# A change to a kernel

A Trainium2 kernel in raw Bass. Each change is traced through the code before it is run; then its result is given, and at the end why.

## The inputs

The reference program's inputs, by name, type and shape:

~~~text
x: float32 [128, 64, 1024]
cond_128: float32 [128, 128]
fside_S_0: float32 [64]
L0_cond_W0: float32 [128, 128]
L0_cond_b0: float32 [128]
L0_cond_W1: float32 [128, 128]
L0_cond_b1: float32 [128]
L0_cond_W2: float32 [128, 8]
L0_cond_b2: float32 [8]
L0_cond_weight: float32 [8, 64, 64, 1]
L0_cond_bias_k: float32 [8, 64]
L0_attn_w_qkv: float32 [1536, 1024]
L0_attn_b_qkv: float32 [1536]
L0_attn_w_o: float32 [1024, 512]
L0_attn_b_o: float32 [1024]
L0_cond2_weight: float32 [64, 16, 9]
L0_cond2_c_weight: float32 [64, 128]
L0_ffn_kernel: bool [1024, 1024]
L0_ffn_scale: float32 []
~~~

## The kernel

This version passes the check below. Parts that the changes do not touch are left out, as marked.

~~~python
from contextlib import ExitStack
import numpy as np
import concourse.bass as bass
from concourse import mybir
F32 = mybir.dt.float32
F32R = mybir.dt.float32r
BF16 = mybir.dt.bfloat16
U8 = mybir.dt.uint8
ALU = mybir.AluOpType
ACT = mybir.ActivationFunctionType
AX = mybir.AxisListType
# ... lines 12 to 17 stand in the diff
HP = HEADS // 2
QKV = 3 * PART
EXPERTS = 8
TAPS, PAD = 9, 4
GROUPS = 4
GC = SEQ // GROUPS
PH = P // GC
NJ = HID // PH
# ... lines 26 to 36 stand in the diff
    with eng.Fori(loop_from // 2, loop_to // 2) as r:
        step(r, 0)
        step(r, 1)
    for s in range(loop_to, last + 1):
        step(s // 2, s % 2)
def build(nc, x, cond, fside, w0, b0, w1, b1, w2, b2, experts, bias_k,
          w_qkv, b_qkv, w_o, b_o, conv_w, ctx_w, ffn_k, ffn_scale, out):
# ... lines 44 to 51 left out
    with ExitStack() as whole:
        def sb(name, shape, dt=F32):
            return whole.enter_context(nc.sbuf_tensor(name, shape, dt))
        ident = sb("ident", [P, P])
        with ExitStack() as setup:
            setup_tiles = setup_tensors(nc, setup)
        late = Late()
        late.wo_rows = sb("wo_rows", [P, PH, PART])
        late.kernel_u8 = sb("kernel_u8", [P, PH, HID], U8)
        late.conv_rows = sb("conv_rows", [SEQ, GC, TAPS])
# ... lines 62 to 68 stand in the diff
        late.wo_hi = sb("wo_hi", [P, HP, HID], F32R)
        late.wo_lo = sb("wo_lo", [P, HP, HID], F32R)
        late.bands = sb("bands", [P, 2, GROUPS, P])
        late.vals = sb("vals_in", [P, 2, HP, P])
        late.x_sb = sb("x_res", [P, 2, HID])
        attend(nc, x_rows, cond, fside, w0, b0, w1, b1, w2, b2, experts, bias_k, ctx_w, w_qkv, b_qkv,
               w_o, b_o, conv_w, ffn_k, ffn_scale, ident, setup_tiles, late, w_hi, w_lo, exp_d, mix_d, aggb_d, convb_d, vals_d)
        feed_forward(nc, x_rows, ident, late, convb_d, vals_d, x1_d, out_rows)
class Late:
    pass
class Setup:
    pass
# ... lines 81 to 87 stand in the diff
KS = PARTS * PARTS * EXPERTS
OG = P // EXPERTS
MIXES = SEQ * SEQ // BANK
def setup_tensors(nc, stack):
    def sb(name, shape, dt=F32):
        return stack.enter_context(nc.sbuf_tensor(name, shape, dt))
# ... lines 94 to 129 left out
def attend(nc, x_rows, cond, fside, w0, b0, w1, b1, w2, b2, experts, bias_k, ctx_w, w_qkv, b_qkv,
           w_o, b_o, conv_w, ffn_k, ffn_scale, ident, st, late, w_hi, w_lo, exp_d, mix_d, aggb_d, convb_d, vals_d):
    with ExitStack() as ctx:
        def sb(name, shape, dt=F32):
            return ctx.enter_context(nc.sbuf_tensor(name, shape, dt))
        def bank(name):
            return ctx.enter_context(nc.psum_tensor(name, [P, BANK], F32))
        def sem(name):
            return ctx.enter_context(nc.semaphore(name))
# ... lines 139 to 154 stand in the diff
        row_sum = sb("row_sum", [P, HEADS])
        row_inv = sb("row_inv", [P, HEADS])
        probs = sb("probs", [P, HEADS, P])
        probs_t = sb("probs_t", [P, HEADS, P])
        vals = sb("vals", [P, 2, HP, P])
# ... lines 160 to 178 stand in the diff
        rows_in = [sem(f"rows_in{n}") for n in range(WB)]
        zeroed, consts, masks = sem("zeroed"), sem("consts"), sem("masks")
        chain_pe, chain_act, chain_dve = sem("chain_pe"), sem("chain_act"), sem("chain_dve")
        mix_acc, mix_out = sem("mix_acc"), [sem("mix_out0"), sem("mix_out1")]
        mix_stored = [sem(f"mix_stored{n}") for n in range(MIX_SLOTS)]
        biases_stored, late_in = sem("biases_stored"), sem("late_in")
        attn_first = sem("attn_first")
# ... lines 186 to 197 stand in the diff
            gate(0)
            for f in range(FT):
# ... lines 200 to 205 left out
        def wt_out(w, n):
            f, half = n // 2, n % 2
            return w[:, 4 * half:4 * half + 4, f * P:(f + 1) * P]
        with nc.Block() as block:
# ... lines 210 to 216 stand in the diff
                        sp.dma_start(late.x_sb[:, n, :], x_rows[n]).then_inc(attn_first, 16)
                def load_tile(f):
# ... lines 219 to 221 left out
                def load_small(*loads):
                    for dst, src, done in loads:
                        sp.dma_start(dst, src).then_inc(done, 16)
# ... lines 225 to 228 left out
                def load_late():
                    sp.wait_ge(wt_acc, 2 * FT)
                    for dst, src in ((late.wo_rows[:, :, :], w_o.rearrange("(j p) n -> j p n", p=PH)),
# ... lines 232 to 235 left out
                        sp.dma_start(dst, src).then_inc(late_in, 16)
                def load_x(t, r, c):
                    if live(t - 2):
                        sp.wait_ge(y_added, 2 * (t - 1))
                    sp.dma_start(x_sb[:, c, :], x_rows[t]).then_inc(inputs_in[c], 16)
                def load_mix(t, r, c):
                    for b in range(2):
                        half = slice(SEQ * b, SEQ * b + SEQ)
                        sp.dma_start(mix_sb[half, c, half], mix_pairs[t, half, :]).then_inc(inputs_in[c], 16)
                    sp.dma_start(aggb_sb[:, c, :], aggb_d[t].to_broadcast([P, P])).then_inc(inputs_in[c], 16)
                def store(t, r, c):
# ... lines 247 to 262 stand in the diff
                           (st.w0[:, :], w0, w0_in),
                           (st.b0[:, :], b0.rearrange("(p a) -> p a", a=1), w0_in))
                load_tile(0)
                load_small((st.w1[:, :], w1, w1_in),
                           (st.b1[:, :], b1.rearrange("(p a) -> p a", a=1), w1_in),
                           (st.w2[:, :], w2, w2_in),
                           (st.b2[:, :], b2.rearrange("(a k) -> a k", a=1).to_broadcast([BATCH, EXPERTS]), w2_in))
# ... lines 270 to 283 left out
                for n in range(0, MIXES, 2):
                    store_mixed(n)
                    store_mixed(n + 1)
                    if n == 2:
# ... lines 288 to 290 left out
                        load_x(0, 0, 0)
                    if n < 4:
                        load_tile(8 + n // 2)
                sp.wait_ge(cleared, 3)
                sp.wait_ge(biases_stored, 32)
# ... lines 296 to 305 stand in the diff
                for c in range(2):
                    sp.wait_ge(vals_stored[c], 16 * (PAIRS // 2))
            @block.gpsimd
            def _(pool):
                nc.gpsimd.memset(ident[:, :], 0.0).then_inc(zeroed, 1)
                nc.gpsimd.memset(st.tri[:, :], 1.0).then_inc(zeroed, 1)
                pool.wait_ge(zeroed, 2)
                nc.gpsimd.affine_select(out=ident[:, :], in_=ident[:, :], compare_op=ALU.not_equal, fill=1.0,
# ... lines 314 to 319 left out
                def add_masked(t, r, c):
                    pool.wait_ge(scores_cut, t + 1)
# ... lines 322 to 338 stand in the diff
            def _(act):
                def gate(k):
                    if k == 1:
                        act.wait_ge(chain_pe, 2)
                        nc.scalar.activation(st.h1[:, :], qkv_ps[1][:, 0:BATCH], ACT.Gelu,
                                             bias=st.b0[:, 0:1]).then_inc(chain_act, 1)
                    if k == 2:
                        act.wait_ge(chain_pe, 3)
                        nc.scalar.activation(st.h2[:, :], qkv_ps[0][:, 0:BATCH], ACT.Gelu,
# ... lines 348 to 352 left out
                    if mixes_at(k) is not None:
# ... lines 354 to 357 left out
                        nc.scalar.activation(st.mix[:, n % MIX_SLOTS, :], mix_ps[0][:, :], ACT.Copy).then_inc(mix_out[0], 1)
                def tile_high(f):
                    for n in (2 * f, 2 * f + 1):
                        act.wait_ge(wt_acc, n + 1)
                        nc.scalar.activation(wt_out(w_hi, n), wt_ps[n % 4][:, :].rearrange("p (q f) -> p q f", q=4),
                                             ACT.Copy).then_inc(wt_hi, 1)
                def values_out(t, r, c):
# ... lines 365 to 391 stand in the diff
                    for b in range(2):
                        act.wait_ge(probs_turned, 2 * t + b + 1)
                        nc.scalar.activation(probs_t[:, 4 * b:4 * b + 4, :],
                                             y_ps[b][:, :].rearrange("p (a n) -> p a n", a=4),
                                             ACT.Copy).then_inc(probs_t_out, 1)
                def wo_high_part(*phases):
# ... lines 398 to 428 stand in the diff
                dve.wait_ge(consts, 2)
                for b in range(2):
                    rows = slice(SEQ * b, SEQ * b + SEQ)
                    last = nc.vector.tensor_copy(mask[rows, :], st.tri[rows, rows])
                last.then_inc(masks, 1)
                dve.wait_ge(masks, 1)
                nc.vector.tensor_scalar(masked[:, :], mask[:, :], -MASKED, MASKED, ALU.mult, ALU.add).then_inc(masks, 1)
                def gate(k):
                    if k == 0:
                        dve.wait_ge(chain_pe, 1)
                        nc.vector.tensor_copy(st.cond_t[:, :], qkv_ps[0][:, 0:BATCH]).then_inc(chain_dve, 1)
# ... lines 440 to 477 left out
                    if k == 4:
                        dve.wait_ge(chain_pe, 5)
                        nc.vector.tensor_copy(st.att_parts_t[:, :], qkv_ps[0][0:KS, 0:BATCH]).then_inc(chain_dve, 1)
                        nc.vector.tensor_copy(st.att_t[:, :], qkv_ps[0][0:EXPERTS, P:P + BATCH]).then_inc(chain_dve, 1)
                        nc.vector.tensor_copy(st.ctxw_t[:, :], qkv_ps[0][:, 2 * P:2 * P + SEQ]).then_inc(chain_dve, 1)
                    if k == 6:
                        dve.wait_ge(chain_pe, 7)
                        nc.vector.tensor_copy(st.aggb[:, :], qkv_ps[1][:, 0:SEQ]).then_inc(chain_dve, 1)
                        nc.vector.tensor_tensor(st.convb[:, :], qkv_ps[0][:, 0:SEQ], st.fside[:, :],
                                                ALU.add).then_inc(chain_dve, 1)
# ... lines 488 to 493 left out
                def tile_low(f):
                    for n in (2 * f, 2 * f + 1):
# ... lines 496 to 543 stand in the diff
                    nc.vector.reciprocal(row_inv[:, :], row_sum[:, :]).then_inc(inverted, 1)
                def normalise(t, r, c):
                    dve.wait_ge(inverted, t + 1)
                    if live(t - 1):
                        dve.wait_ge(probs_turned, 2 * t)
                    for b in range(2):
                        half = slice(SEQ * b, SEQ * b + SEQ)
                        for parity in range(2):
                            heads = slice(HP * parity, HP * parity + HP)
                            last = nc.vector.tensor_tensor(
                                probs[half, :, half].rearrange("p (a e) f -> p e a f", e=2)[:, parity],
                                exps[half, heads, :],
                                row_inv[half, heads].unsqueeze(2).to_broadcast([SEQ, HP, SEQ]), ALU.mult)
                    last.then_inc(probs_ready, 1)
                def add_bias(t, r, c):
                    for b in range(2):
                        chunks = slice(4 * b, 4 * b + 4)
                        dve.wait_ge(y_acc, 2 * t + b + 1)
                        if live(t - 1):
                            dve.wait_ge(y_low, 2 * t + b - 1)
                        nc.vector.tensor_tensor(y_sum[:, chunks, :], y_ps[b][:, :].rearrange("p (a n) -> p a n", a=4),
# ... lines 565 to 582 stand in the diff
                dve.wait_ge(pad_zero, 1)
# ... lines 584 to 590 stand in the diff
                    if k == 0:
                        pe.wait_ge(cond_in, 16)
                        pe.transpose(qkv_ps[0][:, 0:BATCH], st.cond[:, :], ident[:, :]).then_inc(chain_pe, 1)
                    if k == 1:
                        pe.wait_ge(w0_in, 32)
                        pe.wait_ge(chain_dve, 1)
                        pe.matmul(qkv_ps[1][:, 0:BATCH], st.w0[:, :], st.cond_t[:, :], start=True, stop=True).then_inc(chain_pe, 1)
                    if k == 2:
                        pe.wait_ge(w1_in, 32)
                        pe.wait_ge(chain_act, 1)
                        pe.matmul(qkv_ps[0][:, 0:BATCH], st.w1[:, :], st.h1[:, :], start=True, stop=True).then_inc(chain_pe, 1)
                    if k == 3:
                        pe.wait_ge(w2_in, 32)
                        pe.wait_ge(chain_act, 2)
                        pe.matmul(qkv_ps[1][:, 0:EXPERTS], st.h2[:, :], st.w2[:, :], start=True, stop=True).then_inc(chain_pe, 1)
# ... lines 606 to 626 left out
                def turn_tile(f):
                    pe.wait_ge(rows_in[f % WB], 16 * (f // WB + 1))
                    for n in (2 * f, 2 * f + 1):
                        if n >= 4:
                            pe.wait_ge(wt_lo, n - 3)
                        for q in range(4):
                            h = 4 * (n % 2) + q
                            last = pe.transpose(wt_ps[n % 4][:, q * P:(q + 1) * P],
                                                w_rows[f % WB][:, h * P:(h + 1) * P], ident[:, :])
                        last.then_inc(wt_acc, 1)
                def mix_x(t, r, c):
                    if isinstance(t, int) and t == 0:
# ... lines 639 to 703 stand in the diff
                def turn_wo(*phases):
# ... lines 705 to 750 stand in the diff
        def sb(name, shape, dt=F32):
            return ctx.enter_context(nc.sbuf_tensor(name, shape, dt))
        def bank(name):
            return ctx.enter_context(nc.psum_tensor(name, [P, BANK], F32))
# ... lines 755 to 760 stand in the diff
        conv_ps = [bank("conv_ps0"), bank("conv_ps1")]
# ... lines 762 to 771 stand in the diff
        attn_in = [sem("attn_in0"), sem("attn_in1")]
        convb_in = [sem("convb_in0"), sem("convb_in1")]
        x1_stored = [sem("x1_stored0"), sem("x1_stored1")]
        win_in = [sem("win_in0"), sem("win_in1")]
        x1_in = [sem("x1_in0"), sem("x1_in1")]
        out_stored = [sem("out_stored0"), sem("out_stored1")]
        edges, signed = sem("edges"), sem("signed")
        vals_high, vals_low = sem("vals_high"), sem("vals_low")
        x_biased = sem("x_biased")
        out_acc, x1_ready = sem("out_acc"), sem("x1_ready")
        conv_acc, conv_added, conv_high, conv_low = sem("conv_acc"), sem("conv_added"), sem("conv_high"), sem("conv_low")
        ffn_acc, result_ready = sem("ffn_acc"), sem("result_ready")
        FIRST, LOOP, ENDS, LAST = -3, 2, PAIRS - 4, PAIRS - 1
        H4 = PH // 2
        with nc.Block() as block:
            @block.sync
            def _(sp):
# ... lines 789 to 830 left out
            def _(pool):
# ... lines 832 to 850 left out
            def _(act):
# ... lines 852 to 870 left out
            def _(dve):
# ... lines 872 to 897 left out
                def finish(t, r, c):
# ... lines 899 to 901 left out
                    for b in range(2):
                        cols = slice(b * BANK, (b + 1) * BANK)
# ... lines 904 to 920 left out
            def _(pe):
                def project(t, r, c):
                    pe.wait_ge(vals_low, t + 1)
                    for b in range(2):
# ... lines 925 to 927 left out
                        for a in range(HP):
                            for v, w in ((vals_hi, wo_hi), (vals_hi, wo_lo), (vals_lo, wo_hi)):
                                last = pe.matmul(out_ps[b][:, :], v[:, c, a, :], w[:, a, b * BANK:(b + 1) * BANK],
# ... lines 931 to 933 left out
                def convolve(t, r, c):
                    pe.wait_ge(win_in[c], 16 * PH * (r + 1))
                    for g in range(BG):
                        if g % 4 == 0 and live(t - 1):
                            pe.wait_ge(conv_added, 2 * t + g // 4 - 1)
                        for d in range(2):
                            last = pe.matmul(conv_ps[g // 4][:, (g % 4) * P:(g % 4 + 1) * P],
# ... lines 941 to 944 left out
                def feed(t, r, c):
# ... lines 946 to 948 left out
                    for b in range(2):
# ... lines 950 to 952 left out
                        for p in range(PH):
                            for m in (conv_hi, conv_lo):
                                last = pe.matmul(ffn_ps[b][:, :], m[:, c, p].rearrange("p g o -> p (g o)"), signs[:, p, b * BANK:(b + 1) * BANK],
# ... lines 956 to 986 left out
~~~

## The check

Each version is built for the chip and then run in the instruction-level simulator with its race detector on. The run must end, and the outputs must be finite and agree with the reference within bounds. A version can fail by a data race, a semaphore race, a deadlock, NaN or inf, wrong values, a read of memory that it has not written, or a refusal by the build. The simulator fills memory that was never written with NaN and refuses most reads of bytes that still belong to an earlier tile.

## Change 1, to the kernel above

~~~diff
--- before.py
+++ after.py
@@ -12,6 +12,7 @@
 P = 128
 BATCH, SEQ, HID = 128, 64, 1024
 PAIRS = BATCH // 2
+QUADS = PAIRS // 2
 HC = HID // P
 HEADS, HEAD = 8, 64
 PART = HEADS * HEAD
@@ -26,11 +27,13 @@
 BG = 2 * GROUPS
 BANK = 512
 MASKED = -10000.0
-def live(t):
-    return not isinstance(t, int) or 0 <= t < PAIRS
+def live(t, steps=PAIRS):
+    return not isinstance(t, int) or 0 <= t < steps
 def at(r, c, d):
     r2, c2 = r + (c + d) // 2, (c + d) % 2
     return 2 * r2 + c2, r2, c2
+def pair(q, e):
+    return 2 * q + e, q, e
 def run_steps(eng, step, first, loop_from, loop_to, last):
     for s in range(first, loop_from):
         step(s // 2, s % 2)
@@ -62,7 +65,7 @@
         late.bo = sb("bo_sb", [P, HID])
         late.scale = sb("scale_sb", [P, 1])
         late.conv_pad = sb("conv_pad", [SEQ, CK, GC])
-        late.x1_res = sb("x1_res", [P, 2, PH, NJ])
+        late.conv = sb("conv", [P, PH, BG, GC])
         with ExitStack() as weights:
             w_hi = weights.enter_context(nc.sbuf_tensor("w_hi", [P, HC, QKV], F32R))
             w_lo = weights.enter_context(nc.sbuf_tensor("w_lo", [P, HC, QKV], F32R))
@@ -81,7 +84,7 @@
 CK = 24
 FT = QKV // P
 WB = 7
-OWN = 2
+OWN = 1
 MIX_SLOTS = 4
 EARLY = 9
 PARTS = 3
@@ -139,16 +142,16 @@
         sb("weights_rest", [P, 2 * HC * QKV - (2 * HP * HID + 2 * GROUPS * P + 2 * HP * P + 2 * HID)])
         mask = sb("mask", [P, SEQ])
         masked = sb("masked", [P, SEQ])
-        bias_sb = sb("bias_sb", [P, QKV])
+        qk_bias = sb("qk_bias", [P, 2 * HP])
+        v_bias = sb("v_bias", [P, PART])
         x_sb = sb("x_sb", [P, 2, HID])
         mix_sb = sb("mix_sb", [P, 2, P])
         aggb_sb = sb("aggb_sb", [P, 2, P])
         y_sum = sb("y_sum", [P, HC, P])
-        y_hi = sb("y_hi", [P, 2, HC, P], F32R)
-        y_lo = sb("y_lo", [P, 2, HC, P], F32R)
-        qk = sb("qk", [P, 2, PART])
+        y_hi = sb("y_hi", [P, 2, HC, 2 * P], F32R)
+        y_lo = sb("y_lo", [P, 2, HC, 2 * P], F32R)
         v_sb = sb("v_sb", [P, 2, PART])
-        qk_t = sb("qk_t", [P, 2, HP, P])
+        qk_t = sb("qk_t", [P, 2 * HP, 2 * P])
         scores = sb("scores", [P, HEADS, SEQ])
         row_max = sb("row_max", [P, HEADS])
         exps = sb("exps", [P, HEADS, SEQ])
@@ -160,19 +163,18 @@
         qkv_ps = [bank("qkv_ps0"), bank("qkv_ps1")]
         y_ps = [bank("y_ps0"), bank("y_ps1")]
         score_ps = [bank("score_ps0"), bank("score_ps1")]
-        turn_ps = [bank("turn_ps0"), bank("turn_ps1")]
+        vals_ps = [bank("vals_ps0"), bank("vals_ps1")]
         inputs_in = [sem("inputs_in0"), sem("inputs_in1")]
         bias_in, cleared = sem("bias_in"), sem("cleared")
         y_acc, y_added, y_high, y_low = sem("y_acc"), sem("y_added"), sem("y_high"), sem("y_low")
         qkv_acc, qkv_out = sem("qkv_acc"), sem("qkv_out")
-        turned, qk_t_out = sem("turned"), sem("qk_t_out")
         scores_acc, scores_cut, scores_masked = sem("scores_acc"), sem("scores_cut"), sem("scores_masked")
         maxed, shifted, exped, summed, inverted = (sem("maxed"), sem("shifted"), sem("exped"), sem("summed"),
                                                    sem("inverted"))
         probs_ready, probs_turned, probs_t_out = sem("probs_ready"), sem("probs_turned"), sem("probs_t_out")
         vals_acc, vals_out = sem("vals_acc"), sem("vals_out")
         vals_stored = [sem("vals_stored0"), sem("vals_stored1")]
-        FIRST, LOOP, ENDS, LAST = -1, 4, PAIRS - 2, PAIRS + 1
+        FIRST, LOOP, ENDS, LAST = -1, 2, QUADS - 2, QUADS
         cond_in, w0_in, w1_in, w2_in, biases_in, experts_in = (sem("cond_in"), sem("w0_in"), sem("w1_in"), sem("w2_in"),
                                                                sem("biases_in"), sem("experts_in"))
         experts_split, parts_stored, parts_in = sem("experts_split"), sem("parts_stored"), sem("parts_in")
@@ -186,12 +188,13 @@
         wo_turned, wo_high, wo_low = sem("wo_turned"), sem("wo_high"), sem("wo_low")
         pad_zero, padded = sem("pad_zero"), sem("padded")
         bands_turned, bands_out = sem("bands_turned"), sem("bands_out")
-        wo_ps = [qkv_ps[0], qkv_ps[1], turn_ps[1]]
+        wo_ps = qkv_ps
         wt_acc, wt_hi, wt_lo = sem("wt_acc"), sem("wt_hi"), sem("wt_lo")
-        wt_ps = [score_ps[0], score_ps[1], turn_ps[0], turn_ps[1]]
+        wt_ps = score_ps + vals_ps
         mix_ps = [y_ps[0], y_ps[1]]
         w_rows = [st.w_rows[:, n, :] for n in range(OWN)] + [
-            probs_t[:, :, :].rearrange("p a n -> p (a n)"), qk[:, :, :].rearrange("p a n -> p (a n)"),
+            probs_t[:, :, :].rearrange("p a n -> p (a n)"), qk_t[:, 0:HP, :].rearrange("p a n -> p (a n)"),
+            qk_t[:, HP:2 * HP, :].rearrange("p a n -> p (a n)"),
             v_sb[:, :, :].rearrange("p a n -> p (a n)"), vals[:, :, :, :].rearrange("p s a n -> p (s a n)"),
             y_sum[:, :, :].rearrange("p a n -> p (a n)")]
         def run_setup(gate, tile, step):
@@ -210,7 +213,7 @@
             @block.sync
             def _(sp):
                 def load_first_attention():
-                    sp.wait_ge(qkv_acc, 3 * PAIRS)
+                    sp.wait_ge(qkv_acc, 6 * QUADS)
                     for n in range(2):
                         sp.wait_ge(vals_stored[n], 16)
                         sp.dma_start(late.vals[:, n, :, :].rearrange("p a n -> p (a n)"), vals_d[n]).then_inc(attn_first, 16)
@@ -247,16 +250,17 @@
                     sp.wait_ge(vals_out, t + 1)
                     sp.dma_start(vals_d[t], vals[:, c, :, :].rearrange("p a n -> p (a n)")).then_inc(vals_stored[c], 16)
                 def step(r, c):
-                    if live(at(r, c, 2)[0]):
-                        if not isinstance(r, int) or at(r, c, 0)[0] >= 0:
-                            load_x(*at(r, c, 2))
-                        load_mix(*at(r, c, 2))
-                    if live(at(r, c, -2)[0]):
-                        store(*at(r, c, -2))
-                    if isinstance(r, int) and at(r, c, 0)[0] == 1:
+                    q = at(r, c, 0)[0]
+                    for e in range(2):
+                        if live(q + 2, QUADS):
+                            load_x(*pair(q + 2, e))
+                            load_mix(*pair(q + 2, e))
+                        if live(q - 1, QUADS):
+                            store(*pair(q - 1, e))
+                        if isinstance(q, int) and q == QUADS and e == 0:
+                            load_first_attention()
+                    if isinstance(q, int) and q == 0:
                         load_late()
-                    if isinstance(r, int) and at(r, c, 0)[0] == PAIRS:
-                        load_first_attention()
                 mix_pairs = mix_d.rearrange("(t b) i o -> t (b i) o", b=2)
                 load_small((st.cond[:, :], cond, cond_in),
                            (st.experts[:, :], experts.rearrange("k (g o) i a -> (k g) (o i a)", g=OG), experts_in),
@@ -296,10 +300,13 @@
                 for n in range(MIX_SLOTS):
                     sp.wait_ge(mix_stored[n], 16 * (MIXES // MIX_SLOTS))
                 load_mix(0, 0, 0)
+                load_x(1, 0, 1)
                 load_tile(10)
                 load_tile(11)
-                load_x(1, 0, 1)
-                sp.dma_start(bias_sb[:, :], b_qkv.rearrange("(a n) -> a n", a=1).to_broadcast([P, QKV])).then_inc(bias_in, 16)
+                load_mix(1, 0, 1)
+                load_small(*[(qk_bias[:, n:n + 1], b_qkv[n * P:(n + 1) * P].rearrange("(p a) -> p a", a=1), bias_in)
+                             for n in range(2 * HP)],
+                           (v_bias[:, :], b_qkv[2 * PART:].rearrange("(a n) -> a n", a=1).to_broadcast([P, PART]), bias_in))
                 run_steps(sp, step, FIRST, LOOP, ENDS, LAST)
                 sp.wait_ge(late_in, 80)
                 sp.wait_ge(attn_first, 64)
@@ -322,17 +329,20 @@
                     nc.gpsimd.tensor_tensor(scores[:, :, :], scores[:, :, :],
                                             masked[:, :].unsqueeze(1).to_broadcast([P, HEADS, SEQ]),
                                             ALU.add).then_inc(scores_masked, 1)
-                def low_part(t, r, c):
+                def low_part(t, r, c, slot):
                     for b in range(2):
                         chunks = slice(4 * b, 4 * b + 4)
                         pool.wait_ge(y_high, 2 * t + b + 1)
-                        nc.gpsimd.tensor_tensor(y_lo[:, c, chunks, :], y_sum[:, chunks, :],
-                                                y_hi[:, c, chunks, :].bitcast(F32), ALU.subtract).then_inc(y_low, 1)
+                        nc.gpsimd.tensor_tensor(y_lo[:, slot, chunks, c * P:(c + 1) * P], y_sum[:, chunks, :],
+                                                y_hi[:, slot, chunks, c * P:(c + 1) * P].bitcast(F32),
+                                                ALU.subtract).then_inc(y_low, 1)
                 def step(r, c):
-                    if live(at(r, c, -1)[0]):
-                        add_masked(*at(r, c, -1))
-                    if live(at(r, c, 1)[0]):
-                        low_part(*at(r, c, 1))
+                    q = at(r, c, 0)[0]
+                    for e in range(2):
+                        if live(q - 1, QUADS):
+                            add_masked(*pair(q - 1, e))
+                        if live(q + 1, QUADS):
+                            low_part(*pair(q + 1, e), at(r, c, 1)[2])
                 run_steps(pool, step, FIRST, LOOP, ENDS, LAST)
                 nc.gpsimd.memset(late.conv_pad[:, :, :], 0.0).then_inc(pad_zero, 1)
             @block.scalar
@@ -365,27 +375,20 @@
                     act.wait_ge(vals_acc, t + 1)
                     if live(t - 2):
                         act.wait_ge(vals_stored[c], 16 * r)
-                    nc.scalar.activation(vals[:, c, :, :], turn_ps[0][:, :].rearrange("p (a n) -> p a n", a=HP),
+                    nc.scalar.activation(vals[:, c, :, :], vals_ps[c][:, :].rearrange("p (a n) -> p a n", a=HP),
                                          ACT.Copy).then_inc(vals_out, 1)
                 def exponent(t, r, c):
                     act.wait_ge(shifted, t + 1)
                     if live(t - 1):
                         act.wait_ge(probs_ready, t)
                     nc.scalar.activation(exps[:, :, :], scores[:, :, :], ACT.Exp).then_inc(exped, 1)
-                def high_part(t, r, c):
-                    if live(t - 2):
-                        act.wait_ge(qkv_acc, 3 * (t - 1))
+                def high_part(t, r, c, slot):
+                    if live(r - 2, QUADS):
+                        act.wait_ge(qkv_acc, 6 * (r - 1))
                     for b in range(2):
                         chunks = slice(4 * b, 4 * b + 4)
                         act.wait_ge(y_added, 2 * t + b + 1)
-                        nc.scalar.activation(y_hi[:, c, chunks, :], y_sum[:, chunks, :], ACT.Copy).then_inc(y_high, 1)
-                def qk_turned_out(t, r, c):
-                    if live(t - 1):
-                        act.wait_ge(scores_acc, t)
-                    for j in range(2):
-                        act.wait_ge(turned, 2 * t + j + 1)
-                        nc.scalar.activation(qk_t[:, j, :, :], turn_ps[j][:, :].rearrange("p (a n) -> p a n", a=HP),
-                                             ACT.Copy).then_inc(qk_t_out, 1)
+                        nc.scalar.activation(y_hi[:, slot, chunks, c * P:(c + 1) * P], y_sum[:, chunks, :], ACT.Copy).then_inc(y_high, 1)
                 def probs_turned_out(t, r, c):
                     if live(t - 1):
                         act.wait_ge(vals_acc, t)
@@ -398,31 +401,38 @@
                     for n in phases:
                         act.wait_ge(wo_turned, n + 1)
                         nc.scalar.activation(late.wo_hi[:, :, n * P:(n + 1) * P],
-                                             wo_ps[n % 3][:, :].rearrange("p (a n) -> p a n", a=HP),
+                                             wo_ps[n % 2][:, :].rearrange("p (a n) -> p a n", a=HP),
                                              ACT.Copy).then_inc(wo_high, 1)
                 def step(r, c):
-                    if live(at(r, c, -2)[0]):
-                        values_out(*at(r, c, -2))
-                    ending = isinstance(r, int) and at(r, c, 0)[0] == PAIRS
+                    q = at(r, c, 0)[0]
+                    ending = isinstance(q, int) and q == QUADS
                     if ending:
-                        wo_high_part(0, 1, 2, 3)
-                    if live(at(r, c, -1)[0]):
-                        exponent(*at(r, c, -1))
+                        wo_high_part(0, 1)
+                    if live(q - 1, QUADS):
+                        exponent(*pair(q - 1, 0))
                     if ending:
-                        wo_high_part(4)
-                    if live(at(r, c, 1)[0]):
-                        high_part(*at(r, c, 1))
-                    if live(at(r, c, 0)[0]):
-                        qk_turned_out(*at(r, c, 0))
-                    if live(at(r, c, -1)[0]):
-                        probs_turned_out(*at(r, c, -1))
+                        wo_high_part(2, 3)
+                    if live(q + 1, QUADS):
+                        high_part(*pair(q + 1, 0), at(r, c, 1)[2])
+                    if live(q - 1, QUADS):
+                        probs_turned_out(*pair(q - 1, 0))
+                        exponent(*pair(q - 1, 1))
+                        values_out(*pair(q - 1, 0))
+                    if ending:
+                        wo_high_part(4, 5)
+                    if live(q + 1, QUADS):
+                        high_part(*pair(q + 1, 1), at(r, c, 1)[2])
+                    if live(q - 1, QUADS):
+                        probs_turned_out(*pair(q - 1, 1))
+                        values_out(*pair(q - 1, 1))
+                    if ending:
+                        wo_high_part(6, 7)
                 run_setup(gate, tile_high, step)
                 run_steps(act, step, 0, LOOP, ENDS, LAST)
-                wo_high_part(5, 6, 7)
                 for d in range(2):
                     act.wait_ge(bands_turned, d + 1)
                     nc.scalar.activation(late.bands[:, d, :, :].rearrange("p g (q o) -> p q g o", q=PH),
-                                         wo_ps[(PH + d) % 3][:, :].rearrange("p (q g o) -> p q g o", q=PH, g=GROUPS),
+                                         wo_ps[(PH + d) % 2][:, :].rearrange("p (q g o) -> p q g o", q=PH, g=GROUPS),
                                          ACT.Copy).then_inc(bands_out, 1)
             @block.vector
             def _(dve):
@@ -496,48 +506,47 @@
                         dve.wait_ge(wt_hi, n + 1)
                         nc.vector.tensor_tensor(wt_out(w_lo, n), wt_ps[n % 4][:, :].rearrange("p (q f) -> p q f", q=4),
                                                 wt_out(w_hi, n).bitcast(F32), ALU.subtract).then_inc(wt_lo, 1)
-                def qkv_part_out(t, r, c, j):
-                    if isinstance(t, int) and t == 0 and j == 0:
-                        dve.wait_ge(bias_in, 16)
-                    dve.wait_ge(qkv_acc, 3 * t + j + 1)
-                    if j < 2:
-                        if live(t - 1):
-                            dve.wait_ge(turned, 2 * t + j - 1)
-                        dst = qk[:, j, :]
-                    else:
-                        if live(t - 2):
-                            dve.wait_ge(vals_acc, t - 1)
-                        dst = v_sb[:, c, :]
-                    nc.vector.tensor_tensor(dst, qkv_ps[(c + j) % 2][:, :], bias_sb[:, j * PART:(j + 1) * PART],
+                def qk_part_out(q, i):
+                    if isinstance(q, int) and q == 0 and i == 0:
+                        dve.wait_ge(bias_in, 16 * (2 * HP + 1))
+                    dve.wait_ge(qkv_acc, 6 * q + i + 1)
+                    if live(q - 1, QUADS):
+                        dve.wait_ge(scores_acc, 2 * q)
+                    nc.vector.tensor_tensor(qk_t[:, 2 * i:2 * i + 2, :],
+                                            qkv_ps[i % 2][:, :].rearrange("p (a n) -> p a n", a=2),
+                                            qk_bias[:, 2 * i:2 * i + 2].unsqueeze(2).to_broadcast([P, 2, 2 * P]),
                                             ALU.add).then_inc(qkv_out, 1)
+                def v_out(t, q, e):
+                    dve.wait_ge(qkv_acc, 6 * q + 4 + e + 1)
+                    if live(t - 2):
+                        dve.wait_ge(vals_acc, t - 1)
+                    nc.vector.tensor_tensor(v_sb[:, e, :], qkv_ps[e][:, :], v_bias[:, :], ALU.add).then_inc(qkv_out, 1)
                 def wo_low_part(*phases):
                     for n in phases:
                         dve.wait_ge(wo_high, n + 1)
                         nc.vector.tensor_tensor(late.wo_lo[:, :, n * P:(n + 1) * P],
-                                                wo_ps[n % 3][:, :].rearrange("p (a n) -> p a n", a=HP),
+                                                wo_ps[n % 2][:, :].rearrange("p (a n) -> p a n", a=HP),
                                                 late.wo_hi[:, :, n * P:(n + 1) * P].bitcast(F32),
                                                 ALU.subtract).then_inc(wo_low, 1)
                 def softmax(t, r, c):
-                    ending = isinstance(t, int) and t == PAIRS - 1
+                    ending = isinstance(t, int) and t >= PAIRS - 2
                     dve.wait_ge(scores_acc, t + 1)
                     if live(t - 1):
                         dve.wait_ge(exped, t)
                     for parity in range(2):
                         last = nc.vector.tensor_tensor(
                             scores[:, HP * parity:HP * parity + HP, :],
-                            score_ps[parity][:, 0:HP * SEQ].rearrange("p (a f) -> p a f", a=HP),
+                            score_ps[parity][:, c * HP * SEQ:(c + 1) * HP * SEQ].rearrange("p (a f) -> p a f", a=HP),
                             mask[:, :].unsqueeze(1).to_broadcast([P, HP, SEQ]), ALU.mult)
                     last.then_inc(scores_cut, 1)
                     if ending:
-                        wo_low_part(0, 1)
+                        wo_low_part(2 * c, 2 * c + 1)
                     dve.wait_ge(scores_masked, t + 1)
                     nc.vector.tensor_reduce(row_max[:, :], scores[:, :, :], AX.X, ALU.max).then_inc(maxed, 1)
                     dve.wait_ge(maxed, t + 1)
                     nc.vector.tensor_tensor(scores[:, :, :], scores[:, :, :],
                                             row_max[:, :].unsqueeze(2).to_broadcast([P, HEADS, SEQ]),
                                             ALU.subtract).then_inc(shifted, 1)
-                    if ending:
-                        wo_low_part(2)
                     dve.wait_ge(exped, t + 1)
                     nc.vector.tensor_reduce(row_sum[:, :], exps[:, :, :], AX.X, ALU.add).then_inc(summed, 1)
                     dve.wait_ge(summed, t + 1)
@@ -565,18 +574,29 @@
                                                 aggb_sb[:, c, :].unsqueeze(1).to_broadcast([P, 4, P]),
                                                 ALU.add).then_inc(y_added, 1)
                 def step(r, c):
-                    t = at(r, c, 0)[0]
-                    if live(t):
-                        qkv_part_out(*at(r, c, 0), 0)
-                    if live(at(r, c, -1)[0]):
-                        softmax(*at(r, c, -1))
-                        normalise(*at(r, c, -1))
-                    if live(t):
-                        qkv_part_out(*at(r, c, 0), 1)
-                    if live(at(r, c, 1)[0]):
-                        add_bias(*at(r, c, 1))
-                    if live(t):
-                        qkv_part_out(*at(r, c, 0), 2)
+                    q = at(r, c, 0)[0]
+                    if live(q, QUADS):
+                        qk_part_out(q, 0)
+                    if live(q - 1, QUADS):
+                        softmax(*pair(q - 1, 0))
+                        normalise(*pair(q - 1, 0))
+                    if live(q, QUADS):
+                        qk_part_out(q, 1)
+                    if live(q + 1, QUADS):
+                        add_bias(*pair(q + 1, 0))
+                    if live(q - 1, QUADS):
+                        softmax(*pair(q - 1, 1))
+                    if live(q, QUADS):
+                        qk_part_out(q, 2)
+                    if live(q - 1, QUADS):
+                        normalise(*pair(q - 1, 1))
+                    if live(q, QUADS):
+                        qk_part_out(q, 3)
+                    if live(q + 1, QUADS):
+                        add_bias(*pair(q + 1, 1))
+                    if live(q, QUADS):
+                        v_out(*pair(q, 0))
+                        v_out(*pair(q, 1))
                 run_setup(gate, tile_low, step)
                 dve.wait_ge(cleared, 3)
                 run_steps(dve, step, 0, LOOP, ENDS, LAST)
@@ -584,7 +604,7 @@
                 dve.wait_ge(late_in, 80)
                 nc.vector.tensor_copy(late.conv_pad[:, 7:7 + TAPS, :],
                                       late.conv_rows[:, :, :].rearrange("o i k -> o k i")).then_inc(padded, 1)
-                wo_low_part(3, 4, 5, 6, 7)
+                wo_low_part(4, 5, 6, 7)
             @block.tensor
             def _(pe):
                 def gate(k):
@@ -639,65 +659,73 @@
                         for b in range(2):
                             pe.wait_ge(mix_out[b], MIXES // 2)
                     pe.wait_ge(inputs_in[c], 64 * (r + 1))
-                    if live(t - 3):
-                        pe.wait_ge(probs_t_out, 2 * (t - 2))
+                    if live(t - 5):
+                        pe.wait_ge(probs_t_out, 2 * (t - 4))
+                    if live(t - 1):
+                        pe.wait_ge(y_added, 2 * t)
                     for h in range(HC):
                         last = pe.matmul(y_ps[h // 4][:, (h % 4) * P:(h % 4 + 1) * P], x_sb[:, c, h * P:(h + 1) * P],
                                          mix_sb[:, c, :], start=True, stop=True)
                         if h % 4 == 3:
                             last.then_inc(y_acc, 1)
-                def qkv_part(t, r, c, j):
-                    if isinstance(t, int) and t == 0:
-                        pe.wait_ge(wt_lo, 2 * (j + 1) * PART // P)
+                def bank_ready(q, i):
+                    if isinstance(q, int) and q == 0:
+                        pe.wait_ge(wt_lo, min(4 * (i + 1), 2 * FT) if i < 4 else 2 * FT)
                         pe.wait_ge(chain_dve, 16)
-                    if j == 0:
-                        pe.wait_ge(y_low, 2 * (t + 1))
-                    if not isinstance(t, int) or 3 * t + j >= 2:
-                        pe.wait_ge(qkv_out, 3 * t + j - 1)
+                    if not isinstance(q, int) or 6 * q + i >= 2:
+                        pe.wait_ge(qkv_out, 6 * q + i - 1)
+                def qk_part(q, i, slot):
+                    if i == 0:
+                        pe.wait_ge(y_low, 4 * (q + 1))
+                    bank_ready(q, i)
+                    for half in range(2):
+                        cols = slice((2 * i + half) * P, (2 * i + half + 1) * P)
+                        n = 0
+                        for h in range(HC):
+                            for w, y in ((w_hi, y_hi), (w_hi, y_lo), (w_lo, y_hi)):
+                                last = pe.matmul(qkv_ps[i % 2][:, half * 2 * P:(half + 1) * 2 * P], w[:, h, cols], y[:, slot, h, :],
+                                                 start=(n == 0), stop=(n == 3 * HC - 1))
+                                n += 1
+                    last.then_inc(qkv_acc, 1)
+                def v_part(q, e, slot):
+                    bank_ready(q, 4 + e)
                     n = 0
                     for h in range(HC):
                         for y, w in ((y_hi, w_hi), (y_hi, w_lo), (y_lo, w_hi)):
-                            last = pe.matmul(qkv_ps[(c + j) % 2][:, :], y[:, c, h, :], w[:, h, j * PART:(j + 1) * PART],
+                            last = pe.matmul(qkv_ps[e][:, :], y[:, slot, h, e * P:(e + 1) * P], w[:, h, 2 * PART:3 * PART],
                                              start=(n == 0), stop=(n == 3 * HC - 1))
                             n += 1
                     last.then_inc(qkv_acc, 1)
-                def turn_qk(t, r, c):
+                def score(t, r, c):
+                    pe.wait_ge(qkv_out, 6 * r + 4)
                     if live(t - 2):
-                        pe.wait_ge(vals_out, t - 1)
-                    for j in range(2):
-                        pe.wait_ge(qkv_out, 3 * t + j + 1)
-                        for a in range(HP):
-                            last = pe.transpose(turn_ps[j][:, a * P:(a + 1) * P], qk[:, j, a * P:(a + 1) * P], ident[:, :])
-                        last.then_inc(turned, 1)
-                def score(t, r, c):
-                    pe.wait_ge(qk_t_out, 2 * (t + 1))
-                    if live(t - 1):
-                        pe.wait_ge(scores_cut, t)
+                        pe.wait_ge(scores_cut, t - 1)
                     pe.nop(nofuse=True)
                     for a in range(HP):
                         for b in range(2):
                             rows = slice(SEQ * b, SEQ * b + SEQ)
                             for parity in range(2):
                                 head = slice(HEAD * parity, HEAD * parity + HEAD)
-                                last = pe.matmul(score_ps[parity][rows, a * SEQ:(a + 1) * SEQ],
-                                                 qk_t[head, 0, a, rows], qk_t[head, 1, a, rows], start=True, stop=True)
+                                cols = slice(c * P + SEQ * b, c * P + SEQ * b + SEQ)
+                                last = pe.matmul(score_ps[parity][rows, (c * HP + a) * SEQ:(c * HP + a + 1) * SEQ],
+                                                 qk_t[head, a, cols], qk_t[head, HP + a, cols], start=True, stop=True)
                     last.then_inc(scores_acc, 1)
                 def turn_probs(t, r, c):
                     pe.wait_ge(probs_ready, t + 1)
-                    pe.wait_ge(y_added, min(2 * (t + 3), 2 * PAIRS) if isinstance(t, int) else 2 * (t + 3))
+                    pe.wait_ge(y_added, min(2 * (t + 5), 2 * PAIRS) if isinstance(t, int) else 2 * (t + 5))
                     for head in range(HEADS):
                         last = pe.transpose(y_ps[head // 4][:, (head % 4) * P:(head % 4 + 1) * P], probs[:, head, :], ident[:, :])
                         if head % 4 == 3:
                             last.then_inc(probs_turned, 1)
                 def values(t, r, c):
                     pe.wait_ge(probs_t_out, 2 * (t + 1))
-                    if live(t + 1):
-                        pe.wait_ge(qk_t_out, 2 * t + 3)
+                    if live(t - 2):
+                        pe.wait_ge(vals_out, t - 1)
                     pe.nop(nofuse=True)
                     for a in range(HP):
                         for parity in range(2):
                             head = 2 * a + parity
-                            last = pe.matmul(turn_ps[0][HEAD * parity:HEAD * parity + HEAD, a * P:(a + 1) * P],
+                            last = pe.matmul(vals_ps[c][HEAD * parity:HEAD * parity + HEAD, a * P:(a + 1) * P],
                                              v_sb[:, c, head * HEAD:(head + 1) * HEAD], probs_t[:, head, :],
                                              start=True, stop=True)
                     last.then_inc(vals_acc, 1)
@@ -705,46 +733,59 @@
                     for n in phases:
                         if n == 0:
                             pe.wait_ge(late_in, 80)
-                            pe.wait_ge(qkv_out, 3 * PAIRS)
-                            pe.wait_ge(qk_t_out, 2 * PAIRS)
-                        if n >= 3:
-                            pe.wait_ge(wo_low, n - 2)
+                            pe.wait_ge(qkv_out, 6 * QUADS)
+                        if n >= 2:
+                            pe.wait_ge(wo_low, n - 1)
                         for a in range(HP):
-                            last = pe.transpose(wo_ps[n % 3][:, a * P:(a + 1) * P], late.wo_rows[:, n, a * P:(a + 1) * P],
+                            last = pe.transpose(wo_ps[n % 2][:, a * P:(a + 1) * P], late.wo_rows[:, n, a * P:(a + 1) * P],
                                                 ident[:, :])
                         last.then_inc(wo_turned, 1)
                 def turn_bands():
                     pe.wait_ge(padded, 1)
                     for d in range(2):
-                        pe.wait_ge(wo_low, PH + d - 2)
+                        pe.wait_ge(wo_low, PH + d - 1)
                         for q in range(PH):
                             first = 7 + PH * d - q
-                            last = pe.transpose(wo_ps[(PH + d) % 3][:, q * SEQ:(q + 1) * SEQ],
+                            last = pe.transpose(wo_ps[(PH + d) % 2][:, q * SEQ:(q + 1) * SEQ],
                                                 late.conv_pad[:, first:first + PH, :].rearrange("o k i -> o (k i)"),
                                                 ident[0:SEQ, 0:SEQ])
                         last.then_inc(bands_turned, 1)
                 def step(r, c):
-                    t = at(r, c, 0)[0]
-                    if live(t):
-                        qkv_part(*at(r, c, 0), 0)
-                    if live(at(r, c, -2)[0]):
-                        values(*at(r, c, -2))
-                    if live(at(r, c, -1)[0]):
-                        score(*at(r, c, -1))
-                    if isinstance(t, int) and t == PAIRS:
-                        turn_wo(0, 1, 2, 3, 4)
-                    if live(t):
-                        qkv_part(*at(r, c, 0), 1)
-                    if live(at(r, c, 1)[0]):
-                        mix_x(*at(r, c, 1))
-                    if live(t):
-                        qkv_part(*at(r, c, 0), 2)
-                        turn_qk(*at(r, c, 0))
-                    if live(at(r, c, -1)[0]):
-                        turn_probs(*at(r, c, -1))
+                    q, _, slot = at(r, c, 0)
+                    if live(q, QUADS):
+                        qk_part(q, 0, slot)
+                    if live(q - 1, QUADS):
+                        score(*pair(q - 1, 0))
+                        score(*pair(q - 1, 1))
+                    if isinstance(q, int) and q == QUADS:
+                        turn_wo(0, 1, 2, 3)
+                    if live(q, QUADS):
+                        qk_part(q, 1, slot)
+                    if live(q + 1, QUADS):
+                        mix_x(*pair(q + 1, 0))
+                    if live(q, QUADS):
+                        qk_part(q, 2, slot)
+                    if live(q - 1, QUADS):
+                        turn_probs(*pair(q - 1, 0))
+                    if live(q, QUADS):
+                        qk_part(q, 3, slot)
+                    if live(q - 1, QUADS):
+                        values(*pair(q - 1, 0))
+                    if isinstance(q, int) and q == QUADS:
+                        turn_wo(4, 5)
+                    if live(q + 1, QUADS):
+                        mix_x(*pair(q + 1, 1))
+                    if live(q, QUADS):
+                        v_part(q, 0, slot)
+                    if live(q - 1, QUADS):
+                        turn_probs(*pair(q - 1, 1))
+                    if live(q, QUADS):
+                        v_part(q, 1, slot)
+                    if live(q - 1, QUADS):
+                        values(*pair(q - 1, 1))
                 run_setup(gate, turn_tile, step)
                 run_steps(pe, step, 0, LOOP, ENDS, LAST)
-                turn_wo(5, 6, 7)
+                turn_wo(6, 7)
                 turn_bands()
 def feed_forward(nc, x_rows, ident, late, convb_d, vals_d, x1_d, out_rows):
     with ExitStack() as ctx:
@@ -755,6 +796,7 @@
         def sem(name):
             return ctx.enter_context(nc.semaphore(name))
         wo_hi, wo_lo, bands, vals, x_sb = late.wo_hi, late.wo_lo, late.bands, late.vals, late.x_sb
+        conv = late.conv
         signs = sb("signs", [P, PH, HID], F32R)
         out_ps = [bank("out_ps0"), bank("out_ps1")]
         ffn_ps = [bank("ffn_ps0"), bank("ffn_ps1")]
@@ -762,10 +804,9 @@
         vals_hi = sb("vals_hi", [P, 2, HP, P], F32R)
         vals_lo = sb("vals_lo", [P, 2, HP, P], F32R)
         x1 = sb("x1", [P, 2, PH, NJ])
-        x1_res = late.x1_res
+        x1_res = sb("x1_res", [P, 2, PH, NJ])
         win = sb("win", [P, 2, BG, NJ + 1])
         convb_sb = sb("convb_sb", [P, 2, BG, GC])
-        conv = sb("conv", [P, PH, BG, GC])
         conv_hi = sb("conv_hi", [P, 2, PH, BG, GC], F32R)
         conv_lo = sb("conv_lo", [P, 2, PH, BG, GC], F32R)
         result = sb("result", [P, 2, HID])
~~~

### Trace

1. The hunks, in order.
   - Constants: `QUADS` = 32, `live` gains `steps`, `pair(q,e)` gives (2q+e, q, e).
   - `late.conv` replaces `late.x1_res`; `OWN` goes 2 to 1.
   - Attend tensors: `qk_bias` and `v_bias` replace `bias_sb`; `y_hi`/`y_lo` hold 256 tokens per slot; `qk` goes; `qk_t` becomes [P, 8, 256].
   - Banks and semaphores: `vals_ps` replaces `turn_ps`; `turned` and `qk_t_out` go; the loop bounds change.
   - Aliases: `wo_ps` = `qkv_ps`, `wt_ps` and `w_rows` are rebuilt.
   - SP: quad step, new load order, nine bias DMAs. Pool: quad step, `slot` on `low_part`.
   - ACT: `qk_turned_out` removed, step reordered. DVE: `qk_part_out`, `v_out`, score column halves, new order.
   - PE: `qk_part`, `v_part`, `score` with column halves, new `values`, `turn_wo` and `turn_bands` waits.
   - Feed-forward: `conv` comes from `late`, `x1_res` becomes local.

2. Does SBUF still fit? Bytes per partition: ident 512. Late: 16384 + 8192 + 576 + 4096 + 4 + 1536 + 4096 = 34884. Weights, or their overlay plus `weights_rest`: 98304. Attend: masks 512, biases 2080, x 8192, mix and aggb 2048, y_sum 4096, y_hi/y_lo 32768, v_sb 4096, qk_t 8192, scores and exps 4096, row vectors 96, probs, probs_t and vals 12288, giving 78464. The total is 212164. The Trainium skill's SBUF page gives about 208 KiB usable, 212992 bytes. It fits by several hundred bytes, and rounding the small tiles costs a few dozen.

3. The late region shrinks by 4096 (`x1_res` 8192 to `conv` 4096). Could `w_hi` now slide onto live setup tiles, which share the region's start? `OWN` removes one row slot of 1024 x 4 = 4096 bytes if `w_rows` is sized by it (its line is left out), so the two shrink together. Feed-forward gains 8192 and loses 4096 locally while late loses 4096: net zero.

4. PSUM: `qkv_ps`, `y_ps`, `score_ps` and `vals_ps` make eight banks, which fits.

5. Staging slots: one own, probs_t, two halves of qk_t (4 x 256 = 1024 floats each), v_sb, vals, y_sum = 7 = `WB`. y_sum is slot 6, so it holds only tile 6; tiles 7 to 11 use slots 0 to 4. `qk_part_out(0, i)` writes qk_t after `qkv_acc`, and the PE projections follow the last turned tile, `wt_lo` reaching 24 by v. The exact place of step -1 in `run_setup` is left out.

6. First trip, q = -1. PE runs `mix_x` for pairs 0 and 1, the second waiting `y_added` >= 2. `inputs_in[1]` gets x, two mix halves and aggb = 64, matching `64 * (r + 1)`. DVE's pair 1 waits `y_low` >= 1 and 2, which Pool supplies after ACT's `high_part`. Bias: 8 + 1 DMAs give 144 = `16 * (2 * HP + 1)`.

7. `qk_part`: w columns are stationary, 256 tokens move, so chunk n holds output features on partitions, matching `qk_bias[:, n:n+1]`. The two halves of one bank are successive groups; the second start clears bits, not data, after the first is finished. Values are right. `wt_lo` >= 4(i+1) covers tiles 2i and 2i+1.

8. Counters on the qkv banks: DVE outputs are q,k chunks 0..3, then v 0,1. `qk_part(q,0)` waits `qkv_out` >= 6q-1, which is `v_out(q-1,0)`, the last user of bank 0. `v_part(q,1)` waits 6q+4, which is `qk_part_out(q,3)`, the last reader of bank 1. Correct.

9. y banks: at q = 10, `mix_x(22)` waits `probs_t_out` >= 36 (pairs to 17); `turn_probs(18)` waits `y_added` >= 46 (pairs to 22); `mix_x(23)` waits 38 (pair 18 out); `turn_probs(19)` waits 48. Each use of a y bank follows the previous reader. The last pairs are clamped to 128.

10. Cycles? At q, DVE `softmax` of the odd pair needs ACT past `probs_turned_out` of the even pair, which needs PE `turn_probs` after `qk_part(q,2)`, which needs only `qkv_out` >= 6q+1. `v_out(q,1)` needs `vals_acc` >= 2q, from `values` after `v_part(q,1)`, which needs only 6q+4. In the drain, `turn_wo(2,3)` needs `wo_low` 1 and 2 from `softmax(62)`, and `turn_wo(4,5)` needs 3 and 4 from `softmax(63)`; ACT's `wo_high_part` calls sit ahead of those. No cycle is found.

11. Score banks: pairs of both parities in time share `score_ps[parity]`, at columns 0..255 (c = 0) and 256..511 (c = 1). `score(t)` waits only `scores_cut` >= t-1, so the softmax of pair t-1 may still be pending. Can PE write one half while DVE reads the other? The Trainium skill's PSUM page says TensorE writing and VectorE reading one bank and quadrant collide even on disjoint columns.

12. Test in the steady state, q = 10. PE issues `score(18)` then `score(19)` back to back. DVE runs `qk_part_out(10,0)` first, and that waits `dve.wait_ge(scores_acc, 2 * q)` = 20, so both scores have landed before `softmax(18)` reads. Then `score(20)` waits `qkv_out` >= 64, raised by `qk_part_out(10,3)`, after `softmax(19)` on DVE; that softmax itself waits `scores_masked`, which follows its PSUM reads. Both directions close, but through `qk_part_out`, not through the score waits.

13. Test in the last trip, q = 32. `if live(q, QUADS): qk_part_out(q, 0)` is false, so the closing wait is absent. DVE goes from `v_out(63)` to `softmax(62)`, whose PSUM read is held only by `dve.wait_ge(scores_acc, t + 1)` = 63. PE issues `score(62)`, then `score(63)`: its waits are `qkv_out` >= 190, already met, and `scores_cut` >= 62, met by `softmax(61)`. Nothing makes `score(63)` wait for `softmax(62)`, or `softmax(62)` for `scores_acc` = 64.

14. Do they overlap in fact? `scores_acc` reaches 63 at the last matmul of `score(62)`; PE then has 16 small matmuls of `score(63)` alternating over both score banks, on all four quadrants. DVE has nothing left in between except possibly finishing `v_out(63)`. It reads columns 0..255 of `score_ps[0]`, then `score_ps[1]`, in the same window. Bytes are disjoint, banks and quadrants are not.

15. Remaining places: `values` has one bank per c with `vals_out` >= t-1. `wo_ps` with two banks waits `wo_low` >= n-1, and bands wait 7 and 8; both match. `load_first_attention` waits `qkv_acc` 192 = 6 x 32.

16. Weighing: space, counters, values and progress close. One place does not: in the drain step, `score(63)` writes the score banks while `softmax(62)` reads them, with no semaphore between. The forecast is a PSUM bank conflict there; the doubt is whether the detector judges by bank or by bytes.

Verdict before the run: it fails with a data race (chance of passing: 30 in 100).

### Result

The version failed with a data race.

~~~text
PsumBankConflict: PSUM bank conflict (core 0): DVE READ(score_ps0) and the earlier PE WRITE(score_ps0) both use PSUM bank 4, partitions 0-31, and nothing orders them: the earlier instruction is PE instruction #10318 and engine DVE is only synchronized with PE instructions through #10305.
Prior Instruction I-3809 :  PE Matmult out=[dt.float32@score_ps0_set+448:[[512, 64], [1, 64]]] in=[dt.float32@qk_t_set+1920:[[2048, 64], [1, 64]], dt.float32@qk_t_set+896:[[2048, 64], [1, 64]]] start_tensor_calc=True stop_tensor_calc=True tile_size=(64, 64) tile_position=(0, 0) 
Current Instruction I-1416 : DVE TensorTensor wait:S[exped]>=62 out=[dt.float32@scores_set:[[512, 128], [1, 256]]] in=[dt.float32@score_ps0_set:[[512, 128], [1, 256]], dt.float32@mask_set:[[64, 128], [0, 4], [1, 64]]] op=AluOpType.mult 
~~~

## Trying a fix

Steps 13 and 14 found it: `exped` >= 62 marks softmax(62); output offset 448 is c = 1, a = 3 of score(63), PE #10318, beyond #10305, where score(62) ends. The softmax must wait for both scores of its quad, which share its banks.

~~~diff
--- before.py
+++ after.py
@@ -531,5 +531,5 @@
                 def softmax(t, r, c):
                     ending = isinstance(t, int) and t >= PAIRS - 2
-                    dve.wait_ge(scores_acc, t + 1)
+                    dve.wait_ge(scores_acc, 2 * (r + 1))
                     if live(t - 1):
                         dve.wait_ge(exped, t)
~~~

In softmax, r is the quad, so the wait asks for 64 at pairs 62 and 63 and adds nothing new where `qk_part_out` already follows both scores. No cycle: score(63) needs `scores_cut` 62, from softmax(61), and stands before `turn_wo` on PE. In the other direction `qkv_out` >= 6r + 4 still places the next quad's scores after the previous softmax. The doubt is a second fault in the drain or in feed-forward that this stop hid. Chance of passing: 88 in 100.

The patched version passed the check.

The run confirms that waiting for 64 closes the drain fault and that nothing it hid fails the check; the patched version was not run on a chip. The patch cures the fault, giving up the overlap of `softmax(62)` with `score(63)`. The try's "must wait for both scores" is too strong: a `scores_cut` wait of 63 in `score(63)` alone would also order the pair. Placed in every step, that wait would deadlock against `qk_part_out(q, 0)`.

## Why change 1 failed

The rule is on the Trainium skill's PSUM page: a TensorE write and a VectorE read in one bank and quadrant at the same time collide, disjoint columns included. A chip overlapping them would raise the error and may read wrong data. Before the change one pair at a time held the score banks, ordered by `scores_acc` t + 1 on DVE and `scores_cut` t on PE.

The trace in hindsight. The forecast was right, and by the true cause; step 13 decided it. Two phrases are false. Step 11's "waits only `scores_cut` >= t-1" omits `pe.wait_ge(qkv_out, 6 * r + 4)`. Step 12's "not through the score waits" contradicts its own account: that `qkv_out` wait, 64 for `score(20)`, stands in `score`. Step 13 does not name the `exped` >= 62 wait that the message prints; DVE had already met it in `softmax(61)`, so it holds nothing more. Steps 3 and 5 rest partly on left-out lines, the size of `st.w_rows` and the body of `run_setup`. The result settles step 16's doubt: for PSUM accesses by different engines the checker judges by bank and partitions, not by bytes. The pass of the patched version agrees with step 16 that space, counters, values and progress close.

To carry over. When two steps come to share a PSUM bank in separate columns, check that accesses by different engines to that bank in the same 32-partition quadrant are ordered, reads and writes alike, and test the drain step, where a neighbouring call that supplied the wait may be skipped.
